# A change to a kernel

A Trainium2 kernel in Tile for eight cores. Each change is traced through the code before it is run; then its result is given, and at the end why.

## The inputs

From the reference program:

~~~python
kernel_name = 'mk_adj_ffn_d1_adj_r2_70d53b'
~~~

The reference program's inputs, by name, type and shape, before any split over the cores:

~~~text
x: bfloat16 [16, 512, 128]
adj: bfloat16 [16, 512, 512]
L0_gnn_w_se: bfloat16 [3, 128]
L0_gnn_b_se: bfloat16 [3]
L0_gnn_conv1_w: bfloat16 [128, 128, 1]
L0_gnn_bn1_g: bfloat16 [128]
L0_gnn_bn1_b: bfloat16 [128]
L0_gnn_bn1_m: bfloat16 [128]
L0_gnn_bn1_v: bfloat16 [128]
L0_gnn_conv2_w: bfloat16 [128, 128, 17]
L0_gnn_bn2_g: bfloat16 [128]
L0_gnn_bn2_b: bfloat16 [128]
L0_gnn_bn2_m: bfloat16 [128]
L0_gnn_bn2_v: bfloat16 [128]
L0_gnn_w_msg: bfloat16 [128, 128]
L0_gnn_b_msg: bfloat16 [128]
L0_gnn_w_ih: bfloat16 [384, 256]
L0_gnn_b_ih: bfloat16 [384]
L0_gnn_w_hh: bfloat16 [384, 128]
L0_gnn_b_hh: bfloat16 [384]
L0_ffn_gamma: bfloat16 [128]
L0_ffn_beta: bfloat16 [128]
L0_ffn_Wr: bfloat16 [128, 8]
L0_ffn_br: bfloat16 [8]
L0_ffn_W1: bfloat16 [8, 128, 256]
L0_ffn_b1: bfloat16 [8, 256]
L0_ffn_W2: bfloat16 [8, 256, 128]
L0_ffn_b2: bfloat16 [8, 128]
~~~

## The kernel

This version passes the check below. Lines that stand in the diff are not repeated here, as marked.

~~~python
import concourse.bass as bass
import concourse.tile as tile
from concourse import mybir
# ... lines 4 to 10 stand in the diff
NB, N, D, E, H, KW = 2, 512, 128, 8, 256, 17
EPS = 1e-5
def input_shard_spec():
    return {"x": (CORES, None, None), "adj": (CORES, None, None)}
def kernel(tc, ins, outs):
# ... lines 16 to 49 stand in the diff
        c1n = cp.tile([128, D], BF16, name="c1n")
        msn = cp.tile([128, D], BF16, name="msn")
        ihn = cp.tile([128, 3, 2 * D], BF16, name="ihn")
        hhn = cp.tile([128, 3, D], BF16, name="hhn")
        bmsg = cp.tile([128, D], BF16, name="bmsg")
# ... lines 55 to 314 stand in the diff
~~~

## The check

Each version is built for the chip and then run in the instruction-level simulator with its race detector on. The run must end, and the outputs must be finite and agree with the reference within bounds. A version can fail by a data race, a semaphore race, a deadlock, NaN or inf, wrong values, a read of memory that it has not written, or a refusal by the build. The simulator fills memory that was never written with NaN and refuses most reads of bytes that still belong to an earlier tile. Tile gives a tile its slot at its first write; tiles of one tag take their slots in the order in which the code first writes them, while other ready work may be reordered; a deadlock over slots is found when the kernel is built.

## Change 1, to the kernel above

~~~diff
--- before.py
+++ after.py
@@ -4,7 +4,9 @@
 from concourse.masks import make_identity
 AF = mybir.ActivationFunctionType
 OP = mybir.AluOpType
+ET = mybir.EngineType
 F32 = mybir.dt.float32
+F16 = mybir.dt.float16
 BF16 = mybir.dt.bfloat16
 AX = mybir.AxisListType
 CORES = ("core_a", "core_b", "hbm")
@@ -16,34 +18,24 @@
     nc = tc.nc
     I = {k.replace("L0_gnn_", "").replace("L0_ffn_", "f_"): v[tuple(slice(None) for _ in v.shape)] for k, v in ins.items()}
     out = outs[0][:, :, :]
+    V, A, G, T = nc.vector, nc.scalar, nc.gpsimd, nc.tensor
     with (
         tc.sbuf_pool(name="c", bufs=1) as cp,
         tc.sbuf_pool(name="w", bufs=2) as wp,
-        tc.sbuf_pool(name="g", bufs=4) as gp,
+        tc.sbuf_pool(name="g", bufs=6) as gp,
         tc.psum_pool(name="ps", bufs=1) as pp,
         tc.tile_pool(name="dr", bufs=1, space=bass.MemoryType.DRAM) as dp,
+        tc.manual_schedule(engines={ET.Activation, ET.Pool}),
     ):
-        nc.scalar.preload_act_table_set("natural_log_exp_and_others")
-        def ps(shape, dt=F32, tag="mm", bufs=4):
-            return pp.tile(shape, dt, tag=tag, bufs=bufs, name=tag)
+        A.preload_act_table_set("natural_log_exp_and_others")
+        def ps(shape=(128, N), dt=F32, tag="mm", bufs=5):
+            return pp.tile(list(shape), dt, tag=tag, bufs=bufs, name=tag)
+        def tp(shape=(128, 4, 128), dt=F16):
+            return ps(shape, dt, tag="tp", bufs=2)
         x_sb = cp.tile([128, NB, 4, D], BF16, name="x_sb")
-        for b in range(NB):
-            nc.sync.dma_start(x_sb[:, b], I["x"][b].rearrange("(p j) d -> p j d", j=4))
-        rows = cp.tile([64, D], BF16, name="rows")
-        R = {}
-        r = 0
-        for i, nm in enumerate(["bn1_g", "bn1_b", "bn1_m", "bn1_v", "bn2_g", "bn2_b", "bn2_m", "bn2_v",
-                   "b_ih", "b_hh", "f_gamma", "f_beta", "f_b1", "w_se"]):
-            ap = I[nm]
-            if nm == "f_b1":
-                ap = ap.rearrange("e (c p) -> (e c) p", p=128)
-            elif nm != "w_se":
-                ap = ap.rearrange("(c p) -> c p", p=128)
-            n = ap.shape[0]
-            nc.scalar.dma_start(rows[r:r + n, :], ap)
-            R[nm] = r
-            r += n
-        NR = r
+        rowsA = cp.tile([11, D], BF16, name="rowsA")
+        rowsB = cp.tile([8, D], BF16, name="rowsB")
+        b1r = cp.tile([8, H], BF16, name="b1r")
         w1sb = cp.tile([128, E, H], BF16, name="w1sb")
         w2sb = cp.tile([128, E, 2, D], BF16, name="w2sb")
         c2n = cp.tile([128, D, KW], BF16, name="c2n")
@@ -55,260 +47,323 @@
         brb = cp.tile([128, E], BF16, name="brb")
         bseb = cp.tile([128, 3], BF16, name="bseb")
         wr = cp.tile([128, E], BF16, name="wr")
-        b2blk = cp.tile([32, 4, D], BF16, name="b2blk")
+        b2r = cp.tile([128, D], BF16, name="b2r")
         adj = cp.tile([128, NB, 4, N], BF16, name="adj")
-        nc.gpsimd.dma_start(bseb[:], I["b_se"].unsqueeze(0).to_broadcast([128, 3]))
-        nc.gpsimd.dma_start(bmsg[:], I["b_msg"].unsqueeze(0).to_broadcast([128, D]))
-        nc.gpsimd.dma_start(brb[:], I["f_br"].unsqueeze(0).to_broadcast([128, E]))
-        nc.sync.dma_start(c1n[:], I["conv1_w"].rearrange("o i k -> o (i k)"))
-        nc.sync.dma_start(msn[:], I["w_msg"])
-        nc.sync.dma_start(c2n[:], I["conv2_w"])
-        nc.sync.dma_start(adj[:, 0], I["adj"][0].rearrange("(j p) m -> p j m", p=128))
-        nc.sync.dma_start(ihn[:], I["w_ih"].rearrange("(c p) k -> p c k", p=128))
-        nc.sync.dma_start(hhn[:], I["w_hh"].rearrange("(c p) k -> p c k", p=128))
-        nc.sync.dma_start(adj[:, 1], I["adj"][1].rearrange("(j p) m -> p j m", p=128))
-        nc.sync.dma_start(wr[:], I["f_Wr"])
-        nc.sync.dma_start(w1sb[:], I["f_W1"].rearrange("e d h -> d e h"))
-        nc.sync.dma_start(w2sb[:], I["f_W2"].rearrange("e (c p) d -> p e c d", p=128))
-        nc.vector.memset(b2blk[:], 0.0)
-        for j in range(4):
-            nc.gpsimd.dma_start(b2blk[8 * j:8 * j + 8, j, :], I["f_b2"])
-        ident = cp.tile([128, 128], BF16, name="ident")
-        make_identity(nc, ident[:])
-        identf = cp.tile([128, 128], F32, name="identf")
-        make_identity(nc, identf[:])
+        ident = cp.tile([128, 128], F16, name="ident")
+        identb = cp.tile([128, 128], BF16, name="identb")
+        halfI = cp.tile([128, 128], F16, name="halfI")
+        S = nc.sync
+        S.dma_start(x_sb[:, 0], I["x"][0].rearrange("(p j) d -> p j d", j=4))
+        S.dma_start(rowsA[0:3, :], I["w_se"])
+        S.dma_start(c2n[:], I["conv2_w"])
+        S.dma_start(c1n[:], I["conv1_w"].rearrange("o i k -> o (i k)"))
+        S.dma_start(x_sb[:, 1], I["x"][1].rearrange("(p j) d -> p j d", j=4))
+        S.dma_start(msn[:], I["w_msg"])
+        S.dma_start(adj[:, 0], I["adj"][0].rearrange("(p j) m -> p j m", j=4))
+        S.dma_start(ihn[:], I["w_ih"].rearrange("(c p) k -> p c k", p=128))
+        S.dma_start(hhn[:], I["w_hh"].rearrange("(c p) k -> p c k", p=128))
+        S.dma_start(adj[:, 1], I["adj"][1].rearrange("(p j) m -> p j m", j=4))
+        S.dma_start(w1sb[:], I["f_W1"].rearrange("e d h -> d e h"))
+        S.dma_start(w2sb[:], I["f_W2"].rearrange("e (p c) d -> p e c d", c=2))
+        RA = {"w_se": 0}
+        for r, nm in enumerate(["bn1_v", "bn2_v", "bn1_g", "bn2_g", "bn1_b", "bn2_b", "bn1_m", "bn2_m"]):
+            RA[nm] = 3 + r
+        row = lambda nm: I[nm].rearrange("(c p) -> c p", p=128)
+        for nm in ("bn1_v", "bn2_v", "bn1_g", "bn2_g"):
+            A.dma_start(rowsA[RA[nm]:RA[nm] + 1, :], row(nm))
+        make_identity(nc, identb[:])
+        for nm in ("bn1_b", "bn2_b", "bn1_m", "bn2_m"):
+            G.dma_start(rowsA[RA[nm]:RA[nm] + 1, :], row(nm))
+        G.dma_start(bseb[:], I["b_se"].unsqueeze(0).to_broadcast([128, 3]))
+        G.dma_start(bmsg[:], I["b_msg"].unsqueeze(0).to_broadcast([128, D]))
+        V.tensor_copy(ident[:], identb[:])
+        V.tensor_scalar_mul(halfI[:], identb[:], 0.5)
         epsc = cp.tile([128, 1], F32, name="epsc")
-        nc.vector.memset(epsc[:], EPS)
-        mhalf = cp.tile([128, 4], F32, name="mhalf")
-        nc.gpsimd.memset(mhalf[:], -0.5)
-        rps = ps([128, NR], BF16)
-        nc.tensor.transpose(rps[:], rows[:NR, :], ident[:NR, :NR])
-        cols = cp.tile([128, NR], F32, name="cols")
-        nc.vector.tensor_copy(cols[:], rps[:])
+        V.memset(epsc[:], EPS)
+        lsc = cp.tile([128, 1], F32, name="lsc")
+        lof = cp.tile([128, 1], F32, name="lof")
+        idv = identb[:].rearrange("p (r k) -> p r k", k=32)
+        V.tensor_reduce(lsc[:], idv[:, :, 0:3], axis=AX.XY, op=OP.add)
+        V.tensor_reduce(lof[:], idv[:, :, 3:5], axis=AX.XY, op=OP.add)
+        V.tensor_scalar_mul(lsc[:], lsc[:], 2.0)
+        V.tensor_scalar_mul(lof[:], lof[:], -1.0)
+        Trow = [cp.tile([128, 4, 4, 32], F16, name="Trow%d" % b) for b in range(NB)]
+        hps_ = [cp.tile([128, N + 16], F16, name="hp%d" % b) for b in range(NB)]
+        xl = [cp.tile([128, 4, D], F16, name="xl%d" % b) for b in range(NB)]
+        xT = [cp.tile([128, N], F16, name="xT%d" % b) for b in range(NB)]
+        xpre = [cp.tile([128, 4, D], F32, name="xpre%d" % b) for b in range(NB)]
+        def ln_in(b):
+            mv = wp.tile([128, 4, 2], F32, name="mv")
+            for j in range(4):
+                s6 = wp.tile([128, 6], F32, name="s6", bufs=4)
+                V.bn_stats(s6[:], x_sb[:, b, j, :])
+                V.bn_aggr(mv[:, j, :], s6[:])
+            rs = wp.tile([128, 4], F32, name="rs")
+            A.activation(rs[:], mv[:, :, 1], AF.Ln, bias=epsc[:], scale=1.0)
+            A.activation(rs[:], rs[:], AF.Exp, bias=0.0, scale=-0.5)
+            for j in range(4):
+                V.tensor_scalar(xl[b][:, j], x_sb[:, b, j], mv[:, j, 0:1], rs[:, j:j + 1], OP.subtract, OP.mult)
+            t = tp()
+            for j in range(4):
+                T.transpose(t[:, j], xl[b][:, j], ident[:])
+            V.tensor_copy(xT[b][:], t[:].rearrange("d j p -> d (j p)"))
+        ln_in(0)
+        t = tp([128, 11], BF16)
+        T.transpose(t[:], rowsA[:], identb[:11, :11])
+        colsA = cp.tile([128, 11], F32, name="colsA")
+        V.tensor_copy(colsA[:], t[:])
         wseT = cp.tile([128, 3], BF16, name="wseT")
-        nc.vector.tensor_copy(wseT[:], cols[:, R["w_se"]:R["w_se"] + 3])
-        def col(nm, i=0):
-            return cols[:, R[nm] + i:R[nm] + i + 1]
-        bnv = cp.tile([128, 2], F32, name="bnv")
-        for i in range(2):
-            nc.vector.tensor_copy(bnv[:, i:i + 1], col("bn%d_v" % (i + 1)))
-        nc.scalar.activation(bnv[:], bnv[:], AF.Ln, bias=epsc[:], scale=1.0)
-        nc.scalar.activation(bnv[:], bnv[:], AF.Exp, bias=0.0, scale=-0.5)
+        V.tensor_copy(wseT[:], t[:, 0:3])
         bsc = cp.tile([128, 2], F32, name="bsc")
         bsh = cp.tile([128, 2], F32, name="bsh")
-        for i in range(2):
-            k = "bn%d_" % (i + 1)
-            nc.vector.tensor_mul(bsc[:, i:i + 1], bnv[:, i:i + 1], col(k + "g"))
-            nc.vector.tensor_mul(bsh[:, i:i + 1], bsc[:, i:i + 1], col(k + "m"))
-            nc.vector.tensor_sub(bsh[:, i:i + 1], col(k + "b"), bsh[:, i:i + 1])
-        bsum = cp.tile([128, 2], F32, name="bsum")
-        nc.vector.tensor_add(bsum[:], cols[:, R["b_ih"]:R["b_ih"] + 2], cols[:, R["b_hh"]:R["b_hh"] + 2])
-        nc.vector.tensor_scalar_mul(bsum[:], bsum[:], 0.5)
-        def wT(dst, src_ap):
-            t = ps([128, 128], BF16)
-            nc.tensor.transpose(t[:], src_ap, ident[:])
-            nc.any.tensor_copy(dst, t[:])
-        c1T = cp.tile([128, D], BF16, name="c1T")
+        A.activation(bsc[:], colsA[:, 3:5], AF.Ln, bias=epsc[:], scale=1.0)
+        A.activation(bsc[:], bsc[:], AF.Exp, bias=0.0, scale=-0.5)
+        V.tensor_mul(bsc[:], bsc[:], colsA[:, 5:7])
+        V.tensor_mul(bsh[:], bsc[:], colsA[:, 9:11])
+        V.tensor_sub(bsh[:], colsA[:, 7:9], bsh[:])
+        c1s = cp.tile([128, D], F16, name="c1s")
+        c2s = cp.tile([128, D, KW], F16, name="c2s")
+        c1T = cp.tile([128, D], F16, name="c1T")
         msT = cp.tile([128, D], BF16, name="msT")
-        c2T = cp.tile([128, KW, D], BF16, name="c2T")
+        c2T = cp.tile([128, KW, D], F16, name="c2T")
         ihT = cp.tile([128, 3, 2, D], BF16, name="ihT")
         hhT = cp.tile([128, 3, D], BF16, name="hhT")
-        wT(c1T[:], c1n[:])
-        wT(msT[:], msn[:])
-        for k in range(KW):
-            wT(c2T[:, k], c2n[:, :, k])
+        V.tensor_scalar_mul(c1s[:], c1n[:], bsc[:, 0:1])
+        V.tensor_scalar_mul(c2s[:], c2n[:], bsc[:, 1:2])
+        t = tp([128, 128], F16)
+        T.transpose(t[:], c1s[:], ident[:])
+        V.tensor_copy(c1T[:], t[:])
+        def conv1(b):
+            hp = hps_[b]
+            c = ps()
+            T.matmul(c[:], lhsT=c1T[:], rhs=xT[b][:].rearrange("d (j p) -> d p j", j=4), start=True, stop=True)
+            A.activation(hp[:, 8:N + 8], c[:], AF.Relu, bias=bsh[:, 0:1], scale=1.0)
+        xcs = [cp.tile([128, N], F16, name="xc%d" % b) for b in range(NB)]
+        def conv2(b):
+            hp = hps_[b]
+            c = ps()
+            T.matmul(c[:], lhsT=ident[:], rhs=xT[b][:].rearrange("d (j p) -> d p j", j=4), start=True, stop=False)
+            for k in range(KW):
+                T.matmul(c[:], lhsT=c2T[:, k], rhs=hp[:, k:k + N], start=False, stop=k == KW - 1)
+            A.activation(xcs[b][:].rearrange("d (j p) -> d p j", j=4), c[:].rearrange("d (p j) -> d p j", j=4), AF.Relu,
+                         bias=bsh[:, 1:2], scale=1.0)
+        for b in range(NB):
+            G.memset(hps_[b][:, 0:8], 0.0)
+            G.memset(hps_[b][:, N + 8:], 0.0)
+            G.memset(Trow[b][:], 0.0)
+        conv1(0)
+        for k0 in range(0, KW, 4):
+            kn = min(4, KW - k0)
+            t = tp([128, 4, 128], F16)
+            for k in range(kn):
+                T.transpose(t[:, k], c2s[:, :, k0 + k], ident[:])
+            A.copy(c2T[:, k0:k0 + kn], t[:, 0:kn])
+        t = tp([128, 128], BF16)
+        T.transpose(t[:], msn[:], identb[:])
+        V.tensor_copy(msT[:], t[:])
+        RB = {"b_ih": 0, "b_hh": 3, "f_gamma": 6, "f_beta": 7}
+        for nm in ("b_ih", "b_hh", "f_gamma", "f_beta"):
+            ap = row(nm)
+            G.dma_start(rowsB[RB[nm]:RB[nm] + ap.shape[0], :], ap)
+        G.dma_start(b1r[:], I["f_b1"])
+        G.dma_start(wr[:], I["f_Wr"])
+        G.dma_start(brb[:], I["f_br"].unsqueeze(0).to_broadcast([128, E]))
+        for j in range(4):
+            G.dma_start(b2r[32 * j:32 * j + 8, :], I["f_b2"])
+        xnms = [cp.tile([128, N], F16, name="xnm%d" % b) for b in range(NB)]
+        def message(b):
+            sps = ps([128, 4, 3])
+            for j in range(4):
+                T.matmul(sps[:, j], lhsT=xT[b][:, j * 128:(j + 1) * 128], rhs=wseT[:], start=True, stop=True)
+            s_ = wp.tile([128, 4, 5], F16, name="s_")
+            V.tensor_tensor(s_[:, :, 0:3], sps[:], bseb[:].unsqueeze(1).to_broadcast([128, 4, 3]), OP.add)
+            s2 = wp.tile([128, 4, 3], F32, name="s2")
+            V.tensor_mul(s2[:], s_[:, :, 0:3], s_[:, :, 0:3])
+            sq = wp.tile([128, 4, 1], F32, name="sq")
+            V.tensor_reduce(sq[:, :, 0], s2[:], axis=AX.X, op=OP.add)
+            V.tensor_copy(s_[:, :, 3:4], sq[:])
+            V.tensor_sub(s_[:, :, 4:5], sq[:], s_[:, :, 3:4])
+            nsq = wp.tile([128, 4], F32, name="nsq")
+            V.tensor_scalar_mul(nsq[:], sq[:, :, 0], -1.0)
+            V.tensor_copy(Trow[b][:, :, :, 0:5], s_[:].unsqueeze(2).to_broadcast([128, 4, 4, 5]))
+            t = tp()
+            for j in range(4):
+                T.transpose(t[:, j], Trow[b][:, j].rearrange("p r k -> p (r k)"), ident[:])
+            R_ = wp.tile([128, N], F16, name="R_")
+            L_ = wp.tile([128, N], F16, name="L_")
+            tf = t[:].rearrange("k j p -> k (j p)")
+            V.tensor_copy(R_[:], tf)
+            V.tensor_scalar(L_[:], tf, lsc[:], lof[:], OP.mult, OP.add)
+            mps = ps([128, 4, D])
+            for i in range(4):
+                T.matmul(mps[:, i], lhsT=xT[b][:, i * 128:(i + 1) * 128], rhs=msT[:], start=True, stop=True)
+            msg = wp.tile([128, 4, D], F16, name="msg")
+            V.tensor_tensor(msg[:], mps[:], bmsg[:].unsqueeze(1).to_broadcast([128, 4, D]), OP.add)
+            V.tensor_scalar_max(msg[:], msg[:], 0.0)
+            AT = wp.tile([128, 4, N], F16, name="AT")
+            dps = []
+            for i in range(4):
+                d = ps()
+                T.matmul(d[:], lhsT=L_[32 * i:32 * i + 5, i * 128:(i + 1) * 128], rhs=R_[32 * i:32 * i + 5, :], start=True, stop=True)
+                dps.append(d)
+            for i in range(4):
+                ex = wp.tile([128, N], F16, name="ex", bufs=3)
+                A.activation(ex[:], dps[i][:], AF.Exp, bias=nsq[:, i:i + 1], scale=1.0)
+                mk = tp([128, 4, 128], BF16)
+                for j in range(4):
+                    T.transpose(mk[:, j], adj[:, b, j, i::4], identb[:])
+                V.tensor_mul(AT[:, i], ex[:], mk[:].rearrange("m j p -> m (j p)"))
+            nps = ps()
+            for i in range(4):
+                T.matmul(nps[:], lhsT=msg[:, i], rhs=AT[:, i], start=i == 0, stop=i == 3)
+            A.copy(xnms[b][:], nps[:])
+        def pre(b):
+            G.tensor_scalar(xpre[b][:], xl[b][:], 0.5, None, OP.mult)
+            G.tensor_tensor(xpre[b][:], xpre[b][:], x_sb[:, b], OP.add)
+        message(0)
+        ln_in(1)
+        conv1(1)
+        conv2(0)
+        message(1)
+        conv2(1)
+        pre(0)
+        pre(1)
+        t = tp([128, 8], BF16)
+        T.transpose(t[:], rowsB[:], identb[:8, :8])
+        colsB = cp.tile([128, 8], F32, name="colsB")
+        V.tensor_copy(colsB[:], t[:])
+        b1c = cp.tile([128, 2, E], F32, name="b1c")
+        t = tp([128, 2, E], BF16)
+        for c in range(2):
+            T.transpose(t[:, c], b1r[:, c::2], identb[:8, :8])
+        V.tensor_copy(b1c[:], t[:])
+        bsum = cp.tile([128, 3], F32, name="bsum")
+        V.tensor_add(bsum[:, 0:2], colsB[:, 0:2], colsB[:, 3:5])
+        V.tensor_scalar_mul(bsum[:, 0:2], bsum[:, 0:2], 0.5)
+        V.tensor_scalar_mul(bsum[:, 2:3], colsB[:, 5:6], 0.5)
+        gam, bet, b_in = colsB[:, 6:7], colsB[:, 7:8], colsB[:, 2:3]
+        for hf in range(2):
+            t = tp([128, 3, 128], BF16)
+            for c in range(3):
+                T.transpose(t[:, c], ihn[:, c, hf * D:(hf + 1) * D], identb[:])
+            V.tensor_copy(ihT[:, :, hf], t[:])
+        t = tp([128, 3, 128], BF16)
         for c in range(3):
-            for hf in range(2):
-                wT(ihT[:, c, hf], ihn[:, c, hf * D:(hf + 1) * D])
-            wT(hhT[:, c], hhn[:, c])
-        y_dram = dp.tile([NB, 32, 128], BF16, name="y_dram")
+            T.transpose(t[:, c], hhn[:, c], identb[:])
+        V.tensor_copy(hhT[:, 0:2], t[:, 0:2])
+        V.tensor_scalar_mul(hhT[:, 2], t[:, 2], 0.5)
+        mhalf = cp.tile([128, 4], F32, name="mhalf")
+        G.memset(mhalf[:], -0.5)
+        A.preload_act_table_set("gelu_and_others")
+        y_dram = dp.tile([NB, 32, 128], F16, name="y_dram")
         mine = [cp.tile([128, 4, D], BF16, name="mine%d" % b) for b in range(NB)]
         every = [cp.tile([128, 8, 4 * D], BF16, name="every%d" % b) for b in range(NB)]
-        xT = cp.tile([128, NB, N], BF16, name="xT")
-        x1s = []
-        st = {}
+        x1s = [cp.tile([128, 4, D], F32, name="x1_%d" % b) for b in range(NB)]
+        xns = [cp.tile([128, N], F16, name="xn%d" % b) for b in range(NB)]
+        wTs = [cp.tile([128, 128], F16, name="wT%d" % b) for b in range(NB)]
+        wBs = [cp.tile([128, 4, E, 128], F16, name="wB%d" % b) for b in range(NB)]
+        wts = [cp.tile([128, 4, 32], F16, name="wt%d" % b) for b in range(NB)]
         for b in range(NB):
-            mv = wp.tile([128, 4, 2], F32, name="mv")
-            for j in range(4):
-                s6 = wp.tile([128, 6], F32, name="s6", bufs=4)
-                nc.vector.bn_stats(s6[:], x_sb[:, b, j, :])
-                nc.vector.bn_aggr(mv[:, j, :], s6[:])
-            rs = wp.tile([128, 4], F32, name="rs")
-            nc.scalar.activation(rs[:], mv[:, :, 1], AF.Ln, bias=epsc[:], scale=1.0)
-            nc.scalar.activation(rs[:], rs[:], AF.Exp, bias=0.0, scale=-0.5)
-            xl = wp.tile([128, 4, D], BF16, name="xl")
-            for j in range(4):
-                nc.vector.tensor_scalar(xl[:, j], x_sb[:, b, j], mv[:, j, 0:1], rs[:, j:j + 1], OP.subtract, OP.mult)
-            xps = ps([128, 4, 128], BF16)
-            for j in range(4):
-                nc.tensor.transpose(xps[:, j], xl[:, j], ident[:])
-            nc.vector.tensor_copy(xT[:, b].rearrange("d (p j) -> d j p", j=4), xps[:])
-            sps = ps([128, 4, 3])
-            for j in range(4):
-                nc.tensor.matmul(sps[:, j], lhsT=xT[:, b, j::4], rhs=wseT[:], start=True, stop=True)
-            L = wp.tile([128, 4, 8], BF16, name="L")
-            Rr = wp.tile([128, 4, 8], BF16, name="Rr")
-            nc.gpsimd.memset(L[:], -1.0)
-            nc.gpsimd.memset(Rr[:], -1.0)
-            nc.vector.tensor_tensor(Rr[:, :, 0:3], sps[:], bseb[:].unsqueeze(1).to_broadcast([128, 4, 3]), OP.add)
-            nc.vector.tensor_scalar_mul(L[:, :, 0:3], Rr[:, :, 0:3], 2.0)
-            s2 = wp.tile([128, 4, 3], F32, name="s2")
-            nc.vector.tensor_mul(s2[:], Rr[:, :, 0:3], Rr[:, :, 0:3])
-            sq = wp.tile([128, 4, 1], F32, name="sq")
-            nc.vector.tensor_reduce(sq[:, :, 0], s2[:], axis=AX.X, op=OP.add)
-            nc.vector.tensor_copy(Rr[:, :, 3:4], sq[:])
-            nc.vector.tensor_sub(Rr[:, :, 4:5], sq[:], Rr[:, :, 3:4])
-            nc.vector.tensor_copy(L[:, :, 5:7], Rr[:, :, 3:5])
-            nc.gpsimd.memset(L[:, :, 7:8], 0.0)
-            LT = wp.tile([8, N], BF16, name="LT")
-            RT = wp.tile([8, N], BF16, name="RT")
-            for src, dst in ((L, LT), (Rr, RT)):
-                t = ps([8, 4, 128], BF16)
-                for j in range(4):
-                    nc.tensor.transpose(t[:, j], src[:, j], ident[:])
-                nc.vector.tensor_copy(dst[:].rearrange("k (p j) -> k j p", j=4), t[:])
-            mps = ps([128, 4, D])
-            for i in range(4):
-                nc.tensor.matmul(mps[:, i], lhsT=xT[:, b, i * 128:(i + 1) * 128], rhs=msT[:], start=True, stop=True)
-            msg = wp.tile([128, 4, D], BF16, name="msg")
-            nc.vector.tensor_tensor(msg[:], mps[:], bmsg[:].unsqueeze(1).to_broadcast([128, 4, D]), OP.add)
-            nc.vector.tensor_scalar_max(msg[:], msg[:], 0.0)
-            AT = wp.tile([128, 4, N], BF16, name="AT")
-            for i in range(4):
-                dps = ps([128, N])
-                nc.tensor.matmul(dps[:], lhsT=LT[:, i * 128:(i + 1) * 128], rhs=RT[:], start=True, stop=True)
-                ex = wp.tile([128, N], BF16, name="ex", bufs=3)
-                nc.scalar.activation(ex[:], dps[:], AF.Exp)
-                mk = ps([128, 4, 128], BF16, tag="mk", bufs=2)
-                for j in range(4):
-                    nc.tensor.transpose(mk[:, j], adj[:, b, j, i * 128:(i + 1) * 128], ident[:])
-                nc.vector.tensor_mul(AT[:, i], ex[:], mk[:].rearrange("m j p -> m (j p)"))
-            nps = ps([128, N])
-            for i in range(4):
-                nc.tensor.matmul(nps[:], lhsT=msg[:, i], rhs=AT[:, i], start=i == 0, stop=i == 3)
-            xnm = wp.tile([128, N], BF16, name="xnm")
-            nc.any.tensor_copy(xnm[:], nps[:])
-            st[b] = dict(xnm=xnm)
-        nc.scalar.preload_act_table_set("gelu_and_others")
-        for b in range(NB):
-            xnm = st[b]["xnm"]
-            hp = wp.tile([128, N + 16], BF16, name="hp")
-            nc.gpsimd.memset(hp[:, 0:8], 0.0)
-            nc.gpsimd.memset(hp[:, N + 8:], 0.0)
-            cps = ps([128, N])
-            nc.tensor.matmul(cps[:], lhsT=c1T[:], rhs=xT[:, b], start=True, stop=True)
-            nc.scalar.activation(hp[:, 8:N + 8], cps[:], AF.Relu, bias=bsh[:, 0:1], scale=bsc[:, 0:1])
-            cps = ps([128, N])
-            for k in range(KW):
-                nc.tensor.matmul(cps[:], lhsT=c2T[:, k], rhs=hp[:, k:k + N], start=k == 0, stop=k == KW - 1)
-            cv = wp.tile([128, N], F32, name="cv")
-            nc.vector.scalar_tensor_tensor(cv[:], cps[:], bsc[:, 1:2], xT[:, b], OP.mult, OP.add)
-            xc = wp.tile([128, N], BF16, name="xc")
-            nc.vector.tensor_scalar(xc[:], cv[:], bsh[:, 1:2], 0.0, OP.add, OP.max)
-            def gate(c, parts):
-                t = ps([128, N])
+            G.memset(wts[b][:], 0.0)
+        def gru(b):
+            xb, xnm, xc = xT[b][:], xnms[b][:], xcs[b][:]
+            def gate(parts, stop=True):
+                g = ps()
                 for i, (w, r_) in enumerate(parts):
-                    nc.tensor.matmul(t[:], lhsT=w, rhs=r_, start=i == 0, stop=i == len(parts) - 1)
-                return t
-            xb = xT[:, b]
-            th = []
-            for c in range(2):
-                t = gate(c, [(hhT[:, c], xb), (ihT[:, c, 1], xnm[:]), (ihT[:, c, 0], xc[:])])
-                tt = wp.tile([128, N], F32, name="th%d" % c)
-                nc.scalar.activation(tt[:], t[:], AF.Tanh, bias=bsum[:, c:c + 1], scale=0.5)
-                th.append(tt)
-            hn = gate(2, [(hhT[:, 2], xb)])
-            nc.vector.tensor_scalar(th[0][:], th[0][:], 0.5, 0.5, OP.mult, OP.add)
-            u = wp.tile([128, N], F32, name="u")
-            nc.vector.scalar_tensor_tensor(u[:], hn[:], col("b_hh", 2), th[0][:], OP.add, OP.mult)
-            gn = gate(2, [(ihT[:, 2, 1], xnm[:]), (ihT[:, 2, 0], xc[:])])
-            nc.vector.tensor_add(u[:], u[:], gn[:])
-            nn = wp.tile([128, N], F32, name="nn")
-            nc.scalar.activation(nn[:], u[:], AF.Tanh, bias=col("b_ih", 2), scale=1.0)
-            nc.vector.tensor_scalar(th[1][:], th[1][:], 0.5, 0.5, OP.mult, OP.add)
-            dd = wp.tile([128, N], F32, name="dd")
-            nc.vector.tensor_sub(dd[:], xb, nn[:])
-            nc.vector.tensor_mul(dd[:], dd[:], th[1][:])
-            gr = wp.tile([128, N], F32, name="gr")
-            nc.vector.tensor_add(gr[:], dd[:], nn[:])
+                    T.matmul(g[:], lhsT=w, rhs=r_, start=i == 0, stop=stop and i == len(parts) - 1)
+                return g
+            g = gate([(hhT[:, 0], xb), (ihT[:, 0, 1], xnm), (ihT[:, 0, 0], xc)])
+            tr = wp.tile([128, N], F16, name="tr")
+            A.activation(tr[:], g[:], AF.Tanh, bias=bsum[:, 0:1], scale=0.5)
+            hn = gate([(hhT[:, 2], xb)])
+            gn = gate([(ihT[:, 2, 1], xnm), (ihT[:, 2, 0], xc)], stop=False)
+            V.tensor_scalar_add(tr[:], tr[:], 1.0)
+            u = wp.tile([128, N], F16, name="u")
+            V.scalar_tensor_tensor(u[:], hn[:], bsum[:, 2:3], tr[:], OP.add, OP.mult)
+            g = gate([(hhT[:, 1], xb), (ihT[:, 1, 1], xnm), (ihT[:, 1, 0], xc)])
+            tz = wp.tile([128, N], F16, name="tz")
+            A.activation(tz[:], g[:], AF.Tanh, bias=bsum[:, 1:2], scale=0.5)
+            T.matmul(gn[:], lhsT=ident[:], rhs=u[:], start=False, stop=True)
+            nn = wp.tile([128, N], F16, name="nn")
+            A.activation(nn[:], gn[:], AF.Tanh, bias=b_in, scale=1.0)
+            dd = wp.tile([128, N], F16, name="dd")
+            V.tensor_sub(dd[:], xb, nn[:])
+            V.tensor_mul(dd[:], dd[:], tz[:])
             gps = ps([128, 4, D])
             for j in range(4):
-                nc.tensor.transpose(gps[:, j], gr[:, j::4], identf[:])
-            x1 = cp.tile([128, 4, D], F32, name="x1_%d" % b)
-            nc.vector.tensor_add(x1[:], gps[:], x_sb[:, b])
+                js = slice(j * 128, (j + 1) * 128)
+                T.matmul(gps[:, j], lhsT=nn[:, js], rhs=halfI[:], start=True, stop=False, skip_group_check=True)
+                T.matmul(gps[:, j], lhsT=dd[:, js], rhs=halfI[:], start=False, stop=True, skip_group_check=True)
+            x1 = x1s[b]
+            V.tensor_add(x1[:], gps[:], xpre[b][:])
             mv = wp.tile([128, 4, 2], F32, name="mv2")
             for j in range(4):
                 s6 = wp.tile([128, 6], F32, name="s62", bufs=4)
-                nc.vector.bn_stats(s6[:], x1[:, j, :])
-                nc.vector.bn_aggr(mv[:, j, :], s6[:])
+                V.bn_stats(s6[:], x1[:, j, :])
+                V.bn_aggr(mv[:, j, :], s6[:])
             rs = wp.tile([128, 4], F32, name="rs2")
-            nc.vector.tensor_scalar(rs[:], mv[:, :, 1], 1.0 + EPS, EPS * EPS, OP.mult, OP.add)
-            nc.gpsimd.tensor_tensor(rs[:], rs[:], mhalf[:], OP.pow)
-            zl = wp.tile([128, 4, D], F32, name="zl")
-            for j in range(4):
-                nc.vector.tensor_scalar(zl[:, j], x1[:, j], mv[:, j, 0:1], rs[:, j:j + 1], OP.subtract, OP.mult)
-            zps = ps([128, 4, 128])
-            for j in range(4):
-                nc.tensor.transpose(zps[:, j], zl[:, j], identf[:])
-            xn = wp.tile([128, N], F32, name="xn")
-            nc.vector.tensor_scalar(xn[:], zps[:].rearrange("d j p -> d (j p)"), col("f_gamma"), col("f_beta"), OP.mult, OP.add)
-            xhi = wp.tile([128, N], BF16, name="xhi")
-            nc.vector.tensor_copy(xhi[:], xn[:])
-            xlo = wp.tile([128, N], BF16, name="xlo")
-            nc.vector.tensor_sub(xlo[:], xn[:], xhi[:])
+            V.tensor_scalar(rs[:], mv[:, :, 1], 1.0 + EPS, EPS * EPS, OP.mult, OP.add)
+            G.tensor_tensor(rs[:], rs[:], mhalf[:], OP.pow)
+            zl = wp.tile([128, 4, D], F16, name="zl")
+            for j in range(4):
+                V.tensor_scalar(zl[:, j], x1[:, j], mv[:, j, 0:1], rs[:, j:j + 1], OP.subtract, OP.mult)
+            t = tp()
+            for j in range(4):
+                T.transpose(t[:, j], zl[:, j], ident[:])
+            xn = xns[b]
+            V.tensor_scalar(xn[:], t[:].rearrange("d j p -> d (j p)"), gam, bet, OP.mult, OP.add)
             lps = ps([128, 4, E])
             for j in range(4):
-                js = slice(j * 128, (j + 1) * 128)
-                nc.tensor.matmul(lps[:, j], lhsT=xhi[:, js], rhs=wr[:], start=True, stop=False)
-                nc.tensor.matmul(lps[:, j], lhsT=xlo[:, js], rhs=wr[:], start=False, stop=True)
+                T.matmul(lps[:, j], lhsT=xn[:, j * 128:(j + 1) * 128], rhs=wr[:], start=True, stop=True)
             lg = wp.tile([128, 4, E], F32, name="lg")
-            nc.vector.tensor_tensor(lg[:], lps[:], brb[:].unsqueeze(1).to_broadcast([128, 4, E]), OP.add)
+            V.tensor_tensor(lg[:], lps[:], brb[:].unsqueeze(1).to_broadcast([128, 4, E]), OP.add)
             mx = wp.tile([128, 4, 8], F32, name="mx")
             for j in range(4):
-                nc.vector.max(mx[:, j], lg[:, j])
+                V.max(mx[:, j], lg[:, j])
             dm = wp.tile([128, 4, 1], F32, name="dm")
-            nc.vector.tensor_sub(dm[:], mx[:, :, 0:1], mx[:, :, 1:2])
+            V.tensor_sub(dm[:], mx[:, :, 0:1], mx[:, :, 1:2])
             t1 = wp.tile([128, 4, 1], F32, name="t1")
-            nc.scalar.activation(t1[:], dm[:], AF.Tanh, bias=0.0, scale=0.5)
-            w2v = wp.tile([128, 4, 1], F32, name="w2v")
-            nc.vector.tensor_scalar(w2v[:], t1[:], -0.5, 0.5, OP.mult, OP.add)
+            A.activation(t1[:], dm[:], AF.Tanh, bias=0.0, scale=0.5)
             k1 = wp.tile([128, 4, E], F32, name="k1")
             k2 = wp.tile([128, 4, E], F32, name="k2")
-            nc.vector.tensor_tensor(k1[:], lg[:], mx[:, :, 0:1].to_broadcast([128, 4, E]), OP.is_ge)
-            nc.vector.tensor_tensor(k2[:], lg[:], mx[:, :, 1:2].to_broadcast([128, 4, E]), OP.is_ge)
-            nc.vector.tensor_mul(k1[:], k1[:], t1[:].to_broadcast([128, 4, E]))
-            nc.vector.tensor_mul(k2[:], k2[:], w2v[:].to_broadcast([128, 4, E]))
-            wt = wp.tile([128, 4, E], BF16, name="wt")
-            nc.vector.tensor_add(wt[:], k1[:], k2[:])
-            tps = ps([32, 128], BF16)
-            nc.tensor.transpose(tps[:], wt[:].rearrange("p j e -> p (j e)"), ident[:])
-            wTt = wp.tile([32, 128], BF16, name="wTt")
-            nc.vector.tensor_copy(wTt[:], tps[:])
-            nc.sync.dma_start(y_dram[b], wTt[:])
-            wB = wp.tile([128, 4, E, 128], BF16, name="wB")
-            nc.sync.dma_start(wB[:].rearrange("q j e p -> q (j e p)"),
-                              y_dram[b].rearrange("r p -> (r p)").unsqueeze(0).to_broadcast([128, 4096]))
-            st[b].update(x1=x1, xhi=xhi, wTt=wTt, wB=wB)
-        for b in range(NB):
-            x1, xhi, wTt, wB = (st[b][k] for k in ("x1", "xhi", "wTt", "wB"))
+            V.tensor_tensor(k1[:], lg[:], mx[:, :, 0:1].to_broadcast([128, 4, E]), OP.is_ge)
+            V.tensor_tensor(k2[:], lg[:], mx[:, :, 1:2].to_broadcast([128, 4, E]), OP.is_ge)
+            w2v = wp.tile([128, 4, 1], F32, name="w2v")
+            V.tensor_scalar(w2v[:], t1[:], -0.5, 0.5, OP.mult, OP.add)
+            V.tensor_mul(k1[:], k1[:], t1[:].to_broadcast([128, 4, E]))
+            V.tensor_mul(k2[:], k2[:], w2v[:].to_broadcast([128, 4, E]))
+            V.tensor_add(wts[b][:, :, 0:E], k1[:], k2[:])
+            t = tp([128, 128], F16)
+            T.transpose(t[:], wts[b][:].rearrange("p j e -> p (j e)"), ident[:])
+            V.tensor_copy(wTs[b][:], t[:])
+            for j in range(4):
+                S.dma_start(y_dram[b, j * 8:(j + 1) * 8], wTs[b][32 * j:32 * j + 8, :])
+            S.dma_start(wBs[b][:].rearrange("q j e p -> q (j e p)"),
+                        y_dram[b].rearrange("r p -> (r p)").unsqueeze(0).to_broadcast([128, 4096]))
+        def ffn(b):
             yps = ps([128, 4, D], tag="y", bufs=1)
-            nc.tensor.matmul(yps[:].rearrange("p j d -> p (j d)"), lhsT=wTt[:], rhs=b2blk[:].rearrange("r j d -> r (j d)"),
-                             start=True, stop=False, skip_group_check=True)
+            for j in range(4):
+                js = slice(32 * j, 32 * j + 8)
+                T.matmul(yps[:, j], lhsT=wTs[b][js, :], rhs=b2r[js, :], start=j == 0, stop=False, skip_group_check=True)
             for e in range(E):
-                for hh in range(2):
-                    hps = ps([128, N])
-                    nc.tensor.matmul(hps[:], lhsT=w1sb[:, e, hh * 128:(hh + 1) * 128], rhs=xhi[:], start=True, stop=True)
-                    g = gp.tile([128, N], BF16, name="g")
-                    nc.scalar.activation(g[:], hps[:], AF.Gelu, bias=col("f_b1", 2 * e + hh), scale=1.0)
-                    hw = gp.tile([128, 4, 128], BF16, name="hw")
-                    nc.vector.tensor_mul(hw[:], g[:].rearrange("h (j p) -> h j p", j=4), wB[:, :, e, :])
-                    last = e == E - 1 and hh == 1
+                for c in range(2):
+                    h = ps()
+                    T.matmul(h[:], lhsT=w1sb[:, e, c::2], rhs=xns[b][:], start=True, stop=True)
+                    g = gp.tile([128, N], F16, name="g")
+                    A.activation(g[:], h[:], AF.Gelu, bias=b1c[:, c, e:e + 1], scale=1.0)
+                    hw = gp.tile([128, 4, 128], F16, name="hw")
+                    V.tensor_mul(hw[:], g[:].rearrange("h (j p) -> h j p", j=4), wBs[b][:, :, e, :])
+                    last = e == E - 1 and c == 1
                     for j in range(4):
-                        nc.tensor.matmul(yps[:, j], lhsT=hw[:, j], rhs=w2sb[:, e, hh], start=False, stop=last and j == 3,
-                                         skip_group_check=True)
-            nc.vector.tensor_add(mine[b][:], yps[:], x1[:])
+                        T.matmul(yps[:, j], lhsT=hw[:, j], rhs=w2sb[:, e, c], start=False, stop=last and j == 3,
+                                 skip_group_check=True)
+            V.tensor_add(mine[b][:], yps[:], x1s[b][:])
             with tc.collective(replica_groups=[list(range(8))], shared_outs=[every[b][:]], sems=1) as cc:
                 (recv,) = cc.sems
                 cc.remote_dma_broadcast_einops(every[b][:], mine[b][:].rearrange("p j d -> p (j d)"), remote_sem=recv, repeat="R p f -> S p R f")
                 cc.wait_inc(recv, 16, acquire=[every[b][:]])
             nc.sync.dma_start(out.rearrange("(r b) (p j) d -> b p r (j d)", b=NB, j=4)[b], every[b][:])
+        gru(0)
+        gru(1)
+        ffn(0)
+        ffn(1)
~~~

### Trace

1. Hunks in order.
   - Header: adds `ET` and `F16`.
   - Pools: `g` goes to 6 buffers. `manual_schedule` covers Activation and Pool. PSUM tags are `mm` 5, `tp` 2, `y` 1.
   - Loads: `rows` splits into `rowsA`, `rowsB`, `b1r`. `b2blk` becomes `b2r`, with copies at partitions 32j. `adj` and `w2sb` are loaded interleaved.
   - Set-up: `identb`, `ident`, `halfI`, `lsc`, `lof`, and batch norm folded into `c1s` and `c2s`.
   - Token layout: `xT[b]` is now stored (j p), token 4p+j.
   - Message: `Trow`, `L_`, `R_`, row-group matmuls into `dps`, and a bias `nsq`.
   - GRU: 0.5 factors folded into `hhT`, `bsum`, `halfI`, `xpre`.
   - Router: fp16 `xn`, and `wts` padded to 32 columns per j.
   - FFN: four K=8 matmuls into `yps`, hidden units split c::2. The collective is unchanged.

2. PSUM space. `mm` 5, `tp` 2 and `y` 1 make 8 banks, the whole of PSUM. A `mm` tile is 512 fp32 = 2 KiB, one bank. A `tp` tile is at most 4*128*2 = 1 KiB, padded to a bank. It fits exactly.

3. Could slots deadlock? In `message` the `mm` order is `sps`, `mps`, `dps` 0..3, `nps`. The sixth tile, `dps` 3, takes the `sps` slot after the add into `s_`. `nps` takes the `mps` slot after the add into `msg`. Neither release needs the tile that waits. In `gru` the order is `g`, `hn`, `gn`, `g`, `gps`, `lps`: `gn` stays open until `u`, and `u` needs only `hn` and `tr`. `lps` reuses the first `g`, already read by Tanh. ACT's written order (Ln/Exp, conv1 Relu, `c2T` copies, four Exps, `xnms` copy) follows the data order, so there is no cycle there.

4. Who writes each new row? `rowsA` 0:3 comes from `w_se`, 3..10 from the eight bn loads (four on A, four on G): all 11 are written before the transpose with `identb[:11, :11]`. `rowsB` gets 0-2, 3-5, 6, 7. `b2r` is written only at 32j..32j+7 and read at `b2r[js, :]`, the same rows. `Trow` and `wts` are zeroed whole before their partial writes. No unwritten byte is read.

5. Does the distance still come out? On partition 32r+k, `lsc` is 1 for k<3, doubled, and `lof` is -1 for k=3,4. So `L_` holds (2s, -1, -1) and `R_` holds (s, hi, lo). The dot product is 2s·s' - |s'|², and the bias `nsq` subtracts |s|². For i=3, `L_[96:101, 384:512]` against `R_[96:101, :]` has the same start partition. Each i has its own `ps()` tile, hence its own bank. The four row groups never share a bank here.

6. Token order. `xl[:, j]` holds token 4p+j and `xT` stores it at j*128+p. The conv rhs `d (j p) -> d p j` restores token order for the shifted taps `hp[:, k:k + N]`, with k from 0 to 16 and last column 528 = N+16. `xcs` is written back to (j p). `adj[:, b, j, i::4]` transposed gives rows m=4m'+i and columns (j p), matching `ex` and `msg[:, i]`. The orders agree.

7. Conv algebra. `c1s` and `c2s` scale output rows by `bsc` before the transpose. The `ident` matmul adds x, and the Relu adds `bsh`. This equals the old relu(scale*conv + x + shift).

8. GRU algebra. `u` = (0.5hn + 0.5b)(tanh+1), which is r(hn+b). `gps` is 0.5 nn + 0.5 tz(x-nn), and `xpre` adds 0.5 x and the residual: the same as n + z(x-n). In `gps`, each j opens with start and closes with the `dd` matmul. If all four `nn` matmuls went first, later starts would clear j=0's bits. The old `lps` loop had the same dependence on TensorE order and its result was right, and TensorE pairs in one bank keep queue order, so the values hold.

9. FFN indexing. `w1sb[:, e, c::2]` gives hidden 2p+c, `w2sb` by `(p c)` gives the same, and `b1r[:, c::2]` too. `y_dram` rows j*8+e come from `wTs` rows 32j+e, and `wBs` reads them as (j e p). They agree.

10. Bias matmuls in `ffn`: `js = slice(32 * j, 32 * j + 8)` and `T.matmul(yps[:, j], lhsT=wTs[b][js, :], rhs=b2r[js, :], start=j == 0, ...)`. `yps` is [128, 4, 128] fp32 = 2 KiB, one bank. The matmul at j=0 starts at partition 0, j=1 at 32, j=2 at 64, j=3 at 96. K=8 each, so the four go to row tiles 0, 32, 64, 96, with M=128 covering all four quadrants. Columns are disjoint (0..127, 128..255, 256..383, 384..511), the bank is not.

11. Does anything order them? All four depend on the same `wTs` copy, `b2r` loads and slot release of `yps`, so they become ready together and stand next to each other on TensorE. The only relation is queue order. On TensorE tiling, the Trainium skill's PSUM page says different row tiles must not access one bank at the same time, that software has to synchronise them, and that at 4 or more columns such writes raised the collision error on trn2. Its TensorE page puts matmuls of different row groups about 4 ns apart, so writes of 128 columns overlap. Nothing between j and j+1 makes j+1 wait on j's completion. Disjoint columns do not help, since the collision goes by bank and quadrant.

12. Does the bit logic save it? j=0 with start clears the bank, and j=1..3 would overwrite cleared columns, which is right if they ran one after another. That answers values only, not overlap. The old kernel had one matmul through `b2blk`, K=32 in a single row tile, so this hazard is new.

13. Remaining places. Mixed fp16/bf16 matmul operands (`xT` with `wseT`, `xns` with `w1sb`) and a three-dimensional rhs against a flat `c[:]`: the Trainium skill does not say either is refused. Transposes keep the input dtype in `tp`. Pool touches only SBUF in `pre` and the `pow`. fp16 `xn` loses bits against the old hi/lo split, but its inputs were already bf16-limited. `gelu_and_others` is loaded after the last Exp in ACT's fixed order.

14. Weighing. The layouts, algebra and slots close. The fault found is step 10: four row tiles writing one `yps` bank with only queue order, met on every schedule at the first `ffn(0)`. The operand-dtype question is weaker and unsupported. The forecast is a PSUM bank conflict reported as a race; the doubt is whether the detector sees row tiles of one engine.

Verdict before the run: it fails with a data race (chance of passing: 36 in 100).

### Result

The version failed with a data race.

~~~text
concourse.bass_interp.WorkerRaceCondition: Worker process crashed during simulation: 1 (exit code 1), 2 (exit code 1), 3 (exit code 1), 4 (exit code 1), 5 (exit code 1), 6 (exit code 1), 7 (exit code 1), 8 (exit code 1)
Worker 1 raised bass_rust.PsumBankConflict: PSUM bank conflict (core 0): PE WRITE(y_756) and the earlier PE WRITE(y_756) both use PSUM bank 7, partitions 0-31, and nothing orders them: the earlier instruction is PE instruction #376 and engine PE is only synchronized with PE instructions through #370. PSUM collision: two Tensor Engine matmuls from different row tiles (stationary operands at SBUF partitions 0 and 32, tiling mode 32x128) write the same PSUM bank quadrant (partitions 0-127 and 0-127) without ordering. The PE array runs different row tiles of one tiling mode concurrently; on trn2 t [cut]
Prior Instruction I-757 :  PE Matmult wait:S[DMASW5_88]>=32 out=[dt.float32@y_756_set:[[512, 128], [1, 128]]] in=[dt.bfloat16@b2r_126_set:[[128, 8], [1, 128]], dt.float16@wT0_556_set:[[128, 8], [1, 128]]] start_tensor_calc=True stop_tensor_calc=False tile_size=(32, 128) tile_position=(0, 0) ldweights=False  layer=timed_kernel
Current Instruction I-758 :  PE Matmult wait:S[DMASW6_88]>=32 out=[dt.float32@y_756_set+128:[[512, 128], [1, 128]]] in=[dt.bfloat16@b2r_126_set+4096:[[128, 8], [1, 128]], dt.float16@wT0_556_set+4096:[[128, 8], [1, 128]]] start_tensor_calc=False stop_tensor_calc=False tile_size=(32, 128) tile_position=(32, 0) ldweights=False  layer=timed_kernel
Prior Instruction Traceback:
File "kernel.py", line 368, in kernel
ffn(0)
File "kernel.py", line 347, in ffn
T.matmul(yps[:, j], lhsT=wTs[b][js, :], rhs=b2r[js, :], start=j == 0, stop=False, skip_group_check=True)
~~~

## Trying a fix

Steps 10 and 11 found this: I-757 and I-758 are the j=0 and j=1 bias matmuls, at row tiles 0 and 32, both writing y_756 in bank 7. One full-height matmul over a zero-padded block `b2r` removes the separate row tiles and keeps the padded `wTs`.

~~~diff
--- before.py
+++ after.py
@@ -48,5 +48,5 @@
         bseb = cp.tile([128, 3], BF16, name="bseb")
         wr = cp.tile([128, E], BF16, name="wr")
-        b2r = cp.tile([128, D], BF16, name="b2r")
+        b2r = cp.tile([128, 4, D], BF16, name="b2r")
         adj = cp.tile([128, NB, 4, N], BF16, name="adj")
         ident = cp.tile([128, 128], F16, name="ident")
@@ -169,6 +169,7 @@
         G.dma_start(wr[:], I["f_Wr"])
         G.dma_start(brb[:], I["f_br"].unsqueeze(0).to_broadcast([128, E]))
+        V.memset(b2r[:], 0.0)
         for j in range(4):
-            G.dma_start(b2r[32 * j:32 * j + 8, :], I["f_b2"])
+            G.dma_start(b2r[32 * j:32 * j + 8, j, :], I["f_b2"])
         xnms = [cp.tile([128, N], F16, name="xnm%d" % b) for b in range(NB)]
         def message(b):
@@ -343,7 +344,6 @@
         def ffn(b):
             yps = ps([128, 4, D], tag="y", bufs=1)
-            for j in range(4):
-                js = slice(32 * j, 32 * j + 8)
-                T.matmul(yps[:, j], lhsT=wTs[b][js, :], rhs=b2r[js, :], start=j == 0, stop=False, skip_group_check=True)
+            T.matmul(yps[:].rearrange("p j d -> p (j d)"), lhsT=wTs[b][:], rhs=b2r[:].rearrange("r j d -> r (j d)"),
+                     start=True, stop=False, skip_group_check=True)
             for e in range(E):
                 for c in range(2):
~~~

Every matmul into `yps` now has K=128 and one row tile, so queue order suffices. The padding rows of `wTs` are zeros transposed from `wts`, and `b2r` is zeroed whole before its four loads, so each column block gets only its own bias. `b2r` grows from 256 to 1024 bytes per partition, and PSUM stays at 8 banks. The remaining risk is a hidden fault later in `ffn`, or fp16 rounding beyond the bounds. Chance of passing: 84 in 100.

The patched version passed the check.

The run confirms that one matmul over the whole of `yps` passes the check in both `ffn` calls; the patched version was not run on a chip. The patch cures the fault, because no second row tile is left to collide. It gives up the four K=8 matmuls and the compact `b2r`, and the one matmul needs all four bias loads. The hunks were tested only together. The code shows no other place to mend: the row-group matmuls into `dps` have a bank each.

## Why change 1 failed

The deciding rule stands in the message and on the Trainium skill's PSUM page: different row tiles may not write one bank at once, and software must order them. Before the change, the single bias matmul through `b2blk` protected these lines.

A chip would be harmed: that page measured error 1004 at 4 or more fp32 columns per matmul, and these have 128. This kernel was not run on a chip.

The trace in hindsight. Steps 10 and 11 decided it, with the right cause.

False steps:
- Step 6, "last column 528 = N+16": at k=16 the slice is 16:528, so the last column read is 527.
- Step 11, "All four depend on the same `wTs` copy, `b2r` loads": each j has its own load, and the two printed matmuls wait on different DMASW semaphores. The finding stands.
- Step 13, "its inputs were already bf16-limited": `x1` is F32, and the old `zl` and `xn` were F32 too.

The result settles step 14's doubt: the detector sees row tiles of one engine. Step 13's mixed fp16 and bf16 operands got past the build, and the patched version, which keeps them and the fp16 `xn`, met the bounds. Step 8 rested partly on the passing kernel's `lps` loop.

To carry over. When matmuls of one tiling mode have stationary operands that lie in different row tiles and would write the same PSUM bank quadrant, check that each writes its own PSUM bank or is ordered by completion; separate columns and TensorE queue order are not enough.
